# A change to a kernel

A Trainium2 kernel in raw Bass for eight cores. Each change is traced through the code before it is run; then its result is given, and at the end why.

## The inputs

From the reference program:

~~~python
kernel_name = 'mk_hybrid_d1_jaxref_1024_02ed6e'
~~~

The reference program's inputs, by name, type and shape, before any split over the cores:

~~~text
L0_attn_a_x: float32 [16, 2048, 1024]
L0_attn_a_Wq: float32 [1024, 1024]
L0_attn_a_bq: float32 [1024]
L0_attn_a_Wk: float32 [1024, 1024]
L0_attn_a_bk: float32 [1024]
L0_attn_a_Wv: float32 [1024, 1024]
L0_attn_a_bv: float32 [1024]
L0_attn_a_Wo: float32 [1024, 1024]
L0_attn_b_Wq: float32 [1024, 1024]
L0_attn_b_Wk: float32 [1024, 1024]
L0_attn_b_Wv: float32 [1024, 1024]
L0_attn_b_Wo: float32 [1024, 1024]
L0_attn_b_bo: float32 [1024]
L0_ffn_Wp1: float32 [1024, 128]
L0_ffn_bp1: float32 [128]
L0_ffn_Wp2: float32 [128, 8]
L0_ffn_bp2: float32 [8]
L0_ffn_W1: float32 [8, 1024, 2048]
L0_ffn_b1: float32 [8, 2048]
L0_ffn_W2: float32 [8, 2048, 1024]
L0_ffn_b2: float32 [8, 1024]
L0_ffn_Wo: float32 [1024, 1024]
L0_ffn_bo: float32 [1024]
~~~

## The kernel

This version passes the check below. Parts that the changes do not touch are left out, as marked.

~~~python
import numpy as np
from contextlib import ExitStack
import concourse.bass as bass
import concourse.mybir as mybir
from concourse.bass_utils import run_bass_kernel_spmd
from concourse.bass_core_rust import IndirectOffsetOnAxis
F32 = mybir.dt.float32
BF16 = mybir.dt.bfloat16
I32 = mybir.dt.int32
ALU = mybir.AluOpType
AX = mybir.AxisListType
AF = mybir.ActivationFunctionType
B, S, D = 16, 2048, 1024
H, HD = 16, 64
NSEQ = 2
NT = S // 128
NG = S // 512
# ... lines 18 to 22 left out
SCALE_B = float(64 ** -0.25)
# ... lines 24 to 28 left out
SEMS = (
# ... lines 30 to 37 left out
    "lna",
# ... lines 39 to 41 left out
    "tr",
    "tra",
# ... lines 44 to 51 left out
    "ones",
    "wks", "wr0", "wr1",
    "vmm",
    "vev",
    "qmh",
    "qmm",
    "qev",
    "st",
    "ex",
    "pvh",
    "pv",
    "nev",
    "nrm",
    "omh",
    "om",
    "res",
    "xl",
    "rl0", "rl1", "rl2", "rl3", "bo3",
    "rpe",
    "rac",
    "rdv",
    "rpl",
# ... lines 74 to 80 stand in the diff
    "rev",
    "prep",
    "padd",
    "bq_",
    "bk_",
    "bv_",
    "qsm",
    "qex",
    "qn",
    "qt",
    "qte",
    "kst",
    "kex",
    "vcp",
    "ks",
    "ksd",
    "ctx",
    "cne",
    "att",
    "aev",
    "az",
)
class Table:
# ... lines 104 to 110 left out
    def N(self, sem, key=None, by=1):
        self.n[sem] = self.n.get(sem, 0) + by
        if key is not None:
            self.at[sem, key] = self.n[sem]
        return by
    def V(self, sem, key):
        return self.at[sem, key] if self.known else self.at.get((sem, key), 1)
    def last(self, sem):
        return self.n[sem]
def emit(nc, T):
    N, V, last = T.N, T.V, T.last
# ... lines 122 to 138 left out
    sm = {name: es.enter_context(nc.semaphore(name)) for name in SEMS}
# ... lines 140 to 209 left out
    def layer(n, w1, w2, wo, h, xnT, rs, bo, xn, xt, more):
# ... lines 211 to 216 left out
        f.xnT = [put(xnT[i], f"f_xnT{n}{i}", [128, NCH, 512], BF16) for i in range(2)]
# ... lines 218 to 220 left out
        f.xt = put(xt, f"f_xt{n}", [128, 8, D])
        f.r1 = put(more, f"r1_{n}", [128, 4])
        return f
    F_ = {1: layer(1, (0, 64), (136, 48), 32, 96, (152, 112), 120, 128, 132, 160, 192),
          3: layer(3, (0, 64), (32, 48), 96, 128, (120, 112), 144, 152, 156, 160, 192)}
    def router_place(tag, off, off_w):
# ... lines 227 to 238 left out
        r.lg = sb(f"lg_{tag}", [128, NEXP])
# ... lines 240 to 252 left out
    b_xne = put(44, "b_xne", [128, D], BF16)
    b_xn = put(152, "b_xn", [128, 2, D], BF16)
    b_xnT = put(156, "b_xnT", [128, 2, NCH, 128], BF16)
    qsub = put(160, "qsub", [128, D])
    eq = sb("eq", [128, 2, D], BF16)
# ... lines 258 to 266 left out
    mx16 = sb("mx16", [128, H])
    sm16 = sb("sm16", [128, H])
    kk = sb("kk", [128, 2, NCH])
    rk = sb("rk", [128, 2, NCH])
    def extra(j):
        return (j - 9) // 2 if j in (9, 11, 13, 15) else None
    def b_slot(k):
        return (k + 4) % 6
    wide = [es.enter_context(nc.psum_tensor(f"wide{i}", [128, 2, 512], F32)) for i in range(2)]
    bank = [es.enter_context(nc.psum_tensor(f"bank{i}", [128, 512], F32)) for i in range(4, 8)]
    half = [wide[0][:, 0, :], wide[0][:, 1, :], wide[1][:, 0, :], wide[1][:, 1, :]] + [b[:] for b in bank]
    def flip(i):
        return half[i].bitcast(BF16).rearrange("p (c t) -> p c t", c=NCH)
# ... lines 280 to 290 left out
    def stats_at(s, ci):
        t0 = 4 if s == 0 else 8
        tt = flip_at(s, ci)
        return ([t0, t0 + 1] if ci == 0 else []) + ([tt + 2] if tt is not None and tt + 2 < NT else [])
# ... lines 295 to 298 left out
    def ln_sem(s, t):
        return "lnv" if s == 1 and t < 8 else "lna"
    def pool_init(g):
# ... lines 302 to 305 left out
        for b in range(NG):
            g.wait_ge(sm["const"], last("const"))
            g.memset(poff[32 * b:32 * b + 32, :], float(512 * b)).then_inc(sm["const"], N("const"))
        g.wait_ge(sm["const"], last("const"))
# ... lines 310 to 313 left out
        g.wait_ge(sm["const"], last("const"))
        g.iota(pos[:], pattern=[[1, 512]], base=0, channel_multiplier=0, allow_small_or_imprecise_dtypes=True)
        g.wait_ge(sm["const"], last("const"))
# ... lines 317 to 321 left out
        g.wait_ge(sm["const"], last("const"))
# ... lines 323 to 338 left out
        g.memset(lnk[:], float(-np.log(SCALE_B)))
# ... lines 340 to 345 left out
    def pool_rstd(g, key):
# ... lines 347 to 349 left out
        g.wait_ge(sm["lnr"], last("lnr"))
        g.tensor_tensor(rn[:, i, 0:1], rn[:, i, 0:1], mhalf[:, 0:1], ALU.pow).then_inc(sm["lnr"], N("lnr"))
        g.wait_ge(sm["lnr"], last("lnr"))
# ... lines 353 to 359 left out
    def pool_attn_a(g, n):
        for s in range(NSEQ):
# ... lines 362 to 366 left out
            for g_ in range(NG):
                if s == 1 and g_ == 1:
                    pool_router_ones(g, 1, 0)
                for c in range(NCH):
# ... lines 371 to 378 left out
                    if s == 0 and c == 7:
                        if g_ == 0:
                            load_w(g, n, "wq", w_q, dr["aWqT"])
                        elif g_ == 1:
# ... lines 383 to 385 left out
                        elif g_ == 2:
# ... lines 387 to 395 left out
            if s == 1:
                g.wait_ge(sm["rdv"], V("rdv", (1, 0, "idx")))
# ... lines 398 to 425 left out
    def gather_w1(g, n, s, cs):
        for c in cs:
            g.indirect_dma_start(F_[n].w1[s][:, c, :], None, dr["fW1"][:],
# ... lines 429 to 433 left out
    def gather_w2(g, n, s, cs):
        for c in cs:
            if c >= 8:
                g.wait_ge(sm[f"g2{c % 8}"], V(f"g2{c % 8}", (n, s, c - 8)))
            g.indirect_dma_start(F_[n].w2[s][c // 8][:, c % 8, :], None, dr["fW2"][:],
# ... lines 439 to 446 left out
    def pool_router(g, n, s):
        r = R_[n, s]
        g.wait_ge(sm["rdv"], V("rdv", (n, s, "var")))
        g.tensor_tensor(r.var[:], r.var[:], mhalf[:, 0:1], ALU.pow).then_inc(sm["rpl"], N("rpl", (n, s, "rstd")))
    def pool_ffn(g, n):
        f = F_[n]
# ... lines 453 to 458 left out
        for G in range(2 * NG):
# ... lines 460 to 464 left out
            elif n == 1:
# ... lines 466 to 470 left out
            for tl in range(4):
# ... lines 472 to 475 left out
                g.tensor_add(f.xt[:, k % 8, :], f.xt[:, k % 8, :], f.bo[:]).then_inc(sm["padd"], N("padd", (n, k)))
            if G == 1:
                pool_router(g, n, 1)
                g.wait_ge(sm["rdv"], V("rdv", (n, 1, "idx")))
# ... lines 480 to 492 left out
    def pool_attn_b(g, n):
        nj = NSEQ * NT
        for k in range(nj - 5, nj):
            stored(g, (1, k))
        g.memset(cn[:], 0.0).then_inc(sm["az"], N("az", (n, "cn")))
        for j in range(nj):
# ... lines 499 to 502 left out
            g.wait_ge(sm["lna"], V("lna", (n, j)))
# ... lines 504 to 509 left out
            g.wait_ge(sm["qsm"], V("qsm", (n, j, "rec")))
            if j > 1:
                g.wait_ge(sm["qt"], V("qt", (n, j - 2)))
            g.tensor_tensor(qn_[:, j % 2, :].rearrange("p (h d) -> p h d", h=H),
                            eq[:, j % 2, :].rearrange("p (h d) -> p h d", h=H),
                            sm16[:, :, None].broadcast_to([128, H, HD]), ALU.mult
                            ).then_inc(sm["qn"], N("qn", (n, j)))
            if j + 2 < nj:
                pool_rstd(g, (n, j + 2))
            if extra(j + 1) is not None:
                pool_rstd(g, (3, extra(j + 1)))
# ... lines 521 to 523 left out
            if i == 0:
                g.wait_ge(sm["rdv"], V("rdv", (3, 0, "idx")))
            if 0 <= i < 4:
                gather_w1(g, 3, 0, range(2 * i, 2 * i + 2))
            elif 4 <= i < 8:
                gather_w2(g, 3, 0, range(2 * i - 8, 2 * i - 6))
            elif i == 8:
                g.wait_ge(sm["bq_"], V("bq_", (n, nj - 1, 1)))
# ... lines 532 to 541 left out
    def store_x(sy, n, key, src, s, t):
        i = stores[0] % 4
        if stores[0] >= 4:
            sy.wait_ge(sm[f"sd{i}"], last(f"sd{i}"))
# ... lines 546 to 548 left out
    def stored(sy, key):
        i = T.at.get(("slot", key), 0)
        sy.wait_ge(sm[f"sd{i}"], V(f"sd{i}", key))
    def all_stored(sy):
        for i in range(4):
            sy.wait_ge(sm[f"sd{i}"], last(f"sd{i}"))
# ... lines 555 to 560 left out
    def store_o(sy, s, t):
        sy.wait_ge(sm["res"], V("res", (0, s, t, 1)))
# ... lines 563 to 573 left out
    def sp_attn_a(sy, n):
        sy.dma_start(bq_c[:], dr["abq_fm"][:]).then_inc(sm["bq"], N("bq", n, 16))
        sy.dma_start(bk_c[:], dr["abk_fm"][:]).then_inc(sm["bk"], N("bk", n, 16))
        for t in range(NT):
            if t > 3:
                sy.wait_ge(sm["lna"], V("lna", (n, 0, t - 4)))
# ... lines 580 to 583 left out
        for s in range(NSEQ):
            for t in range(12):
                if t > 0:
                    stored(sy, (0, s, t - 1))
                elif s == 0:
                    sy.wait_ge(sm["lna"], V("lna", (n, 0, 12)))
                load_o(sy, s, t)
                for r in (2 * (t - 8), 2 * (t - 8) + 1):
                    if t >= 8 and s == 0:
                        if r > 0:
                            sy.wait_ge(sm["lnv"], V("lnv", (n, 1, r - 1)))
                        else:
                            sy.wait_ge(sm["lna"], V("lna", (n, 0, 13)))
                        load_kv(sy, 1, r)
                    elif t >= 8 and r < 4:
# ... lines 599 to 602 left out
            if s == 0:
# ... lines 604 to 610 left out
                stored(sy, (0, s, 11))
# ... lines 612 to 615 left out
                stored(sy, (0, s, 12))
                load_o(sy, s, 15)
                store_o(sy, s, 13)
                stored(sy, (0, s, 13))
# ... lines 620 to 625 left out
                for t in range(10, NT):
                    sy.wait_ge(sm["lna"], V("lna", (n, 1, t - 2)))
                    load_kv(sy, 1, t)
                sy.wait_ge(sm["lna"], V("lna", (n, 1, NT - 2)))
            else:
                stored(sy, (0, s, 11))
# ... lines 632 to 634 left out
                for k in range(4):
                    load_x(sy, 1, (1, k), f"ld{k + 4}", F_[1].xt[:, k, :], 0, k)
# ... lines 637 to 641 left out
    def flip_x(sy, n, k):
        f = F_[n]
        sy.wait_ge(sm["lna"], V("lna", (n, k)))
        sy.dma_start_transpose(f.xnT[k // 4 % 2][:, :, k % 4 * 128:(k % 4 + 1) * 128], f.xn[:, k % 2, :]
                               ).then_inc(sm[f"xt{k % 4}"], N(f"xt{k % 4}", (n, k), 16))
    def f_ld(k):
        return f"ld{(k + 4) % 8}"
    def sp_ffn(sy, n):
        f = F_[n]
# ... lines 651 to 653 left out
        else:
            sy.wait_ge(sm["lna"], V("lna", (2, NSEQ * NT - 1)))
        sy.dma_start(f.bo[:], dr["fbo"][0:1, :].partition_broadcast(128)).then_inc(sm["bo3"], N("bo3", n, 16))
        nk = NSEQ * NT
        for k in range(0 if n == 3 else 4, 8):
            load_x(sy, n, (n, k), f_ld(k), f.xt[:, k % 8, :], k // NT, k % NT)
        load_router(sy, n, 1)
        for k in range(4, 8):
            flip_x(sy, n, k)
        for k in range(nk):
            sy.wait_ge(sm["res"], V("res", (n, k, 1)))
            store_x(sy, n, (n, k), f.xt[:, k % 8, :], k // NT, k % NT)
            if k + 8 < nk:
                stored(sy, (n, k))
                load_x(sy, n, (n, k + 8), f_ld(k + 8), f.xt[:, k % 8, :], (k + 8) // NT, (k + 8) % NT)
            if k % 4 == 3:
                for kk in range(k + 5, min(k + 9, nk)):
                    flip_x(sy, n, kk)
            if k == nk - 5 and n == 1:
                sy.wait_ge(sm["rdv"], V("rdv", (n, 1, "idx")))
                sy.dma_start(bbo_bc[:], dr["bbo"][0:1, :].partition_broadcast(128)).then_inc(sm["bo"], N("bo", 2, 16))
                sy.wait_ge(sm["hm"], V("hm", (n, 2 * NG - 1, NFC - 1)))
                for j in range(2):
                    load_b(sy, 2, j)
# ... lines 678 to 693 stand in the diff
                    sy.wait_ge(sm["lna"], V("lna", (3, e - 1)))
                stored(sy, (n, e))
                load_x(sy, 3, (3, "pre", e), "ldp", b_xe[:], 0, e)
            if k == NT:
                stored(sy, (n, NT - 1))
                load_router(sy, 3, 0)
    def sp_program(sy):
        sp_attn_a(sy, 0)
        sp_ffn(sy, 1)
        sp_attn_b(sy, 2)
        sp_ffn(sy, 3)
        all_stored(sy)
    def pe_flip(t, src, bk, sem, key):
        for c in range(NCH):
            ins = t.transpose(flip(bk)[:, c, :], src[:, c * 128:(c + 1) * 128], ident[:])
        ins.then_inc(sm[sem], N(sem, key))
    def slot_x(s, g_):
        return ring5[(3 * s + g_) % 5]
    def slot_q(s, g_):
        return ring5[(3 * s + 4 + g_) % 5]
    def pe_a_flip(t, n, s, tt):
        t.wait_ge(sm["lna"], V("lna", (n, s, tt)))
        if tt > 1 and ln_sem(s, tt - 2) == "lna":
            t.wait_ge(sm["tra"], V("tra", (n, s, tt - 2)))
        elif s > 0:
            t.wait_ge(sm["res"], V("res", (n, 0, NT - 1, tt % 2)))
            t.wait_ge(sm["trd"], V("trd", (n, s, 7)))
        pe_flip(t, xn_of[0 if s else tt % 2][:], 6 + tt % 2, "tr", (n, s, tt))
    def pe_early_flip(t, sem_key):
        t.wait_ge(sm["lnv"], V("lnv", sem_key))
        pe_flip(t, a_xn[:], 6, "tr", sem_key)
    def pe_router(t, n, s, step, bk):
# ... lines 726 to 730 left out
        elif step == 1:
            t.wait_ge(sm["rdv"], V("rdv", (n, s, "sq")))
            ins = t.matmul(half[bk][:, 8:16], r.ones[:], r.xq[:], start=True, stop=True)
        elif step == 2:
            t.wait_ge(sm["rdv"], V("rdv", (n, s, "xl")))
# ... lines 736 to 739 left out
        else:
            t.wait_ge(sm["rdv"], V("rdv", (n, s, "gcb")))
# ... lines 742 to 777 left out
    def pe_last_out(t, n, s, u):
        if u == 0:
            t.wait_ge(sm["nrm"], V("nrm", (s, NG * NCH - 1)))
        else:
            uu = (NG - 1) * 8 + u - 2
            t.wait_ge(sm["res"], V("res", (n, s, uu // 2, uu % 2)))
# ... lines 784 to 786 left out
    def pe_v(t, n, s, i, after):
        g_, tl, hf = i // 8, i // 2 % 4, i % 2
        if after is not None:
# ... lines 790 to 798 left out
    def pe_attn_a(t, n, s):
# ... lines 800 to 811 left out
        for g_ in range(NG):
            if ln_sem(s, g_ * 4 + 3) == "lna":
                t.wait_ge(sm["tra"], V("tra", (n, s, g_ * 4 + 3)))
            for c in range(NCH):
# ... lines 816 to 821 left out
                if tt is not None:
# ... lines 823 to 830 left out
        for j, i in enumerate(vo):
            if s == 1 and j < 2:
                continue
            if s == 1 and j == 2:
                t.wait_ge(sm["rdv"], V("rdv", (1, 0, "idx")))
# ... lines 836 to 851 left out
        def value_halves(i, rg):
            hp, kc = i // 16 % 8, i % 16
            if rg != turn[0]:
                t.wait_ge(sm["pvh"], last("pvh"))
# ... lines 856 to 878 left out
        def query_half(qg, r, k):
# ... lines 880 to 882 left out
            if k == 8:
                t.wait_ge(sm["qmh"], last("qmh"))
# ... lines 885 to 890 left out
        def out_half(qg, r, k):
# ... lines 892 to 894 left out
            if k == 0:
# ... lines 896 to 898 left out
                else:
                    u = (qg - 1) * 8 + r - 1
                    t.wait_ge(sm["res"], V("res", (n, s, u // 2, u % 2)))
            if k in (7, 15):
                t.wait_ge(sm["omh"], last("omh"))
# ... lines 904 to 928 left out
        for i in range(n_st):
            kc = i % 16
            if i + 2 >= n_st:
                t.wait_ge(sm["ex"], V("ex", (s, i)))
                between(i)
                for j in ([i - 1] if kc == 14 else [i - 1, i]):
                    values_whole(j)
                continue
            held = {0: [], 1: [], 2: [], 3: [i - 3, i - 2], 4: [i - 2, i - 1], 15: [i - 1, i]}.get(kc, [i - 1])
            if kc > 3:
                value_halves(held[0], turn[0])
            if kc == 4:
                value_halves(held[1], turn[0])
            t.wait_ge(sm["ex"], V("ex", (s, i)))
            if kc == 15:
                value_halves(held[1], turn[0])
            scores(i + 2)
            between(i)
            if kc == 2:
                value_halves(i - 2, turn[0])
                value_halves(i - 1, turn[0])
            for j in held:
                value_halves(j, 1 - turn[0])
            if held:
                turn[0] = 1 - turn[0]
    def pe_hidden(t, n, G, fc):
# ... lines 955 to 961 stand in the diff
            else:
                for k in range(G * 4, G * 4 + 4):
                    t.wait_ge(sm[f"xt{k % 4}"], V(f"xt{k % 4}", (n, k)))
        if fc > 1 or G > 0:
            t.wait_ge(sm["hev"], V("hev", (n, G, fc - 2) if fc > 1 else (n, G - 1, NFC - 2 + fc)))
        for c in range(NCH):
            if fc == 0 and G % NG == 0:
                t.wait_ge(sm[f"g1{c}"], V(f"g1{c}", (n, s)))
            ins = t.matmul(half[fc % 2], f.w1[s][:, c, fc * 128:(fc + 1) * 128], f.xnT[G % 2][:, c, :],
                           start=(c == 0), stop=(c == NCH - 1))
        ins.then_inc(sm["hm"], N("hm", (n, G, fc)))
    def pe_ffn(t, n, done):
        f = F_[n]
        for G in range(2 * NG):
            s = G // NG
            for fc in range(done if G == 0 else 0, NFC):
                pe_hidden(t, n, G, fc)
                if G == 0 and n == 1 and 4 <= fc < 12:
                    pe_last_out(t, 0, 1, fc - 4)
            for jc in range(NCH):
                if jc > 1 or G > 0:
                    t.wait_ge(sm["rev"], V("rev", (n, G, jc - 2) if jc > 1 else (n, G - 1, NCH - 2 + jc)))
                for fc in range(NFC):
                    if jc == 0:
                        t.wait_ge(sm["hev"], V("hev", (n, G, fc)))
                        if G % NG == 0:
                            t.wait_ge(sm[f"g2{fc % 8}"], V(f"g2{fc % 8}", (n, s, fc)))
                    ins = t.matmul(half[2 + jc % 2], f.w2[s][fc // 8][:, fc % 8, jc * 128:(jc + 1) * 128], f.h[:, fc, :],
                                   start=(fc == 0), stop=(fc == NFC - 1))
                ins.then_inc(sm["rm"], N("rm", (n, G, jc)))
                if G == 1 and jc % 2 == 0:
# ... lines 993 to 1001 stand in the diff
                if G > 0 or u > 1:
                    t.wait_ge(sm["res"], V("res", (n, k - 1, hf)))
                if G == 1 and u == 0:
                    t.wait_ge(sm["rdv"], V("rdv", (n, 1, "lg")))
                for jc in range(NCH):
                    if u == 0:
                        t.wait_ge(sm["rev"], V("rev", (n, G, jc)))
                        if G == 0 and jc % 4 == 0:
                            t.wait_ge(sm[f"wo{jc // 4}"], V(f"wo{jc // 4}", n))
# ... lines 1011 to 1021 stand in the diff
        att8 = half[4].rearrange("p (c t) -> p c t", c=NCH)
        ks8 = half[4][:, 0:16].rearrange("p (c b) -> p c b", c=NCH)
        def proj(j, w, wname, b0, sem):
            for hf in range(2):
                for cc in range(NCH):
                    if j == 0 and cc % 4 == 0:
                        t.wait_ge(sm[f"{wname}{cc // 4}"], V(f"{wname}{cc // 4}", n))
                    ins = t.matmul(half[b0 + hf], b_xnT[:, j % 2, cc, :], w[:, cc, hf * 512:(hf + 1) * 512],
                                   start=(cc == 0), stop=(cc == NCH - 1))
                ins.then_inc(sm[sem], N(sem, (n, j, hf)))
        def attend(j, b):
            u = j % NT * 2 + b
            if u == 0:
                return
            t.wait_ge(sm["cne"], V("cne", (n, j, b)))
            if b == 0:
                t.wait_ge(sm["qte"], V("qte", (n, j)))
                t.wait_ge(sm["ksd"], V("ksd", (n, j, "rd")))
            elif u > 1:
                t.wait_ge(sm["aev"], V("aev", (n, j, 0)))
            else:
                t.wait_ge(sm["qte"], V("qte", (n, j)))
                t.wait_ge(sm["ksd"], V("ksd", (n, j, "rd")))
            for c in range(NCH):
                ins = t.matmul(att8[:, c, :], cn[:, b, c, :], qts[:, j % 2, c, b * 64:(b + 1) * 64],
                               start=(c == 0), stop=(c == NCH - 1), skip_group_check=True)
            ins.then_inc(sm["att"], N("att", (n, j, b)))
        def context(j, b):
            u = j % NT * 2 + b
            if u == 2 * NT - 1:
                return
            r = slice(b * 64, b * 64 + 64)
            if b == 0:
                t.wait_ge(sm["vcp"], V("vcp", (n, j, 1)))
            if u == 0 and j > 0:
                t.wait_ge(sm["cne"], V("cne", (n, j - 1, 1)))
            for c in range(NCH):
                ins = t.matmul(C[c // 4][:, c % 4, :], kp[r, j % 2, c * 128:(c + 1) * 128],
                               vb[r, j % 2, c * 128:(c + 1) * 128], start=(u == 0 and c % 4 == 0), stop=True,
                               skip_group_check=True, tile_position=(b * 64, 0))
            ins.then_inc(sm["ctx"], N("ctx", (n, j, b)))
# ... lines 1063 to 1069 stand in the diff
            if p >= 0:
                t.wait_ge(sm["qn"], V("qn", (n, p)))
                pe_flip(t, qn_[:, p % 2, :], 5, "qt", (n, p))
                t.wait_ge(sm["kst"], V("kst", (n, p, "out")))
                if p > 0:
                    t.wait_ge(sm["aev"], V("aev", (n, p - 1, 1)))
                for c in range(NCH):
                    ins = t.matmul(ks8[:, c, :], kp[:, p % 2, c * 128:(c + 1) * 128], mask2[:],
                                   start=(c == 0), stop=(c == NCH - 1), skip_group_check=True)
                ins.then_inc(sm["ks"], N("ks", (n, p)))
            if j < nj:
                if j > 1:
                    t.wait_ge(sm["res"], V("res", (n, j - 2, 1)))
                proj(j, x_k, "wk", 6, "bk_")
            else:
                pe_hidden(t, 3, 0, 0)
                pe_hidden(t, 3, 0, 1)
# ... lines 1087 to 1096 stand in the diff
                t.wait_ge(sm["qsm"], V("qsm", (n, j, "sub")))
                proj(j, x_v, "wv", 0, "bv_")
            else:
                pe_hidden(t, 3, 0, 2)
                pe_hidden(t, 3, 0, 3)
# ... lines 1102 to 1115 stand in the diff
            if p >= 0:
                if j < nj:
                    t.wait_ge(sm["kst"], V("kst", (n, j, "out")))
                t.wait_ge(sm["aev"], V("aev", (n, p, 1)))
                if p % NT == 0:
                    t.wait_ge(sm["az"], V("az", (n, p)))
                for hf in range(2):
                    for c in range(NCH):
                        if p == 0 and c % 4 == 0:
                            t.wait_ge(sm[f"wo{c // 4}"], V(f"wo{c // 4}", n))
                        ins = t.matmul(half[6 + hf], af[:, p % 2, c, :], x_o[:, c, hf * 512:(hf + 1) * 512],
                                       start=(c == 0), stop=(c == NCH - 1))
                    ins.then_inc(sm["om"], N("om", (n, p, hf)))
    def pe_program(t):
        t.wait_ge(sm["const"], V("const", "first"))
        t.matmul(half[0][:, 0:1], frow[:], one1[0:1, :], start=True, stop=True).then_inc(sm["frq"], N("frq", "col"))
        for s in range(NSEQ):
            pe_attn_a(t, 0, s)
        pe_ffn(t, 1, 0)
        pe_attn_b(t, 2)
        pe_ffn(t, 3, 6)
    def dve_tables(v, part):
        def step(ins, key=None):
            ins.then_inc(sm["tab"], N("tab", key))
            v.wait_ge(sm["tab"], last("tab"))
# ... lines 1141 to 1159 left out
    def dve_stats(v, key, x, ld, ldkey):
# ... lines 1161 to 1165 left out
        v.wait_ge(sm["lns"], last("lns"))
        v.bn_aggr(mv[:, i, :], st6[:, i % 8, :, :]).then_inc(sm["lns"], N("lns", key))
    def dve_early(v, key, prev, ld, ldkey):
        dve_stats(v, key, x_buf[1], ld, ldkey)
        if prev:
            v.wait_ge(sm["tr"], V("tr", prev))
# ... lines 1172 to 1175 left out
    def dve_early_out(v, key, dst):
        v.wait_ge(sm["tr"], V("tr", key))
        v.tensor_copy(dst, flip(6)).then_inc(sm["trd"], N("trd", key))
# ... lines 1179 to 1181 left out
    def dve_rotate(v, key, psem, bk, dst):
# ... lines 1183 to 1186 left out
        v.wait_ge(sm["rope"], last("rope"))
# ... lines 1188 to 1190 left out
    def dve_rotate_own(v, key, dst):
# ... lines 1192 to 1194 left out
        v.wait_ge(sm["shf"], last("shf"))
        v.tensor_tensor(rt2_a, rt2_a, sin_t[:, g_ * 512:(g_ + 1) * 512], ALU.mult
                        ).then_inc(sm["rope"], N("rope", (key, "t2")))
        v.wait_ge(sm["rope"], last("rope"))
# ... lines 1199 to 1202 left out
    def dve_residual(v, s, u, bk):
# ... lines 1204 to 1209 left out
        v.tensor_tensor(x, x, half[bk], ALU.add).then_inc(sm["res"], N("res", (0, s, tt, hf)))
# ... lines 1211 to 1217 left out
    def dve_attn_a(v, n, s):
# ... lines 1219 to 1231 left out
        for g_ in range(NG):
            sl = slice(g_ * 512, (g_ + 1) * 512)
            for c in range(NCH):
# ... lines 1235 to 1239 left out
                if s == 1 and (g_, c) in ((1, 2), (1, 7), (2, 4), (3, 3)):
                    dve_router(v, 1, 0, ((1, 2), (1, 7), (2, 4), (3, 3)).index((g_, c)), 4)
# ... lines 1242 to 1254 left out
        def normalize(i):
            dst = slot_q(s, i // 8)[:, i % 8, :]
            v.wait_ge(sm["nev"], last("nev"))
            v.tensor_copy(pv_s[0:64, :], pv_x[64:128, 0, :])
            v.tensor_copy(pv_s[64:128, :], pv_x[0:64, 1, :]).then_inc(sm["nrm"], N("nrm"))
            v.wait_ge(sm["nrm"], last("nrm"))
            v.reciprocal(pv_s[:], pv_s[:]).then_inc(sm["nrm"], N("nrm"))
            v.wait_ge(sm["nrm"], last("nrm"))
# ... lines 1263 to 1274 left out
        for i in range(NG * NCH + 1):
            qg, r = i // 8, i % 8
            if i > 0:
# ... lines 1278 to 1286 left out
                if early is not None:
                    dve_early_out(v, (n, 1, early) if s == 0 else (1, early),
                                  slot_x(1, early // 4)[:, :, early % 4 * 128:(early % 4 + 1) * 128] if s == 0 else
                                  F_[1].xnT[0][:, :, early * 128:(early + 1) * 128])
# ... lines 1291 to 1293 left out
            elif qg == NG - 1 and r < 4:
                dve_early(v, (1, r), (1, r - 1) if r > 0 else (n, 1, NT - 1), "ldp", (1, "pre", r))
    def dve_router(v, n, s, part, bk):
        r = R_[n, s]
        def step(ins, key=None):
            ins.then_inc(sm["rdv"], N("rdv", key and (n, s, key)))
            v.wait_ge(sm["rdv"], last("rdv"))
        if part != 2:
            v.wait_ge(sm["rpe"], V("rpe", (n, s, part)))
        if part == 0:
            step(v.reduce_sum(r.mean[:], half[bk][:, 0:8], axis=AX.X), "sum")
            step(v.tensor_scalar_mul(r.mean[:], r.mean[:], 1.0 / D))
            step(v.tensor_scalar(r.xl[:], r.xl[:], r.mean[:], None, ALU.subtract))
            step(v.tensor_mul(r.xq[:], r.xl[:], r.xl[:]), "sq")
        elif part == 1:
            step(v.reduce_sum(r.var[:], half[bk][:, 8:16], axis=AX.X), "sum2")
            step(v.tensor_scalar(r.var[:], r.var[:], 1.0 / D, EPS_LN, ALU.mult, ALU.add), "var")
            v.wait_ge(sm["rpl"], V("rpl", (n, s, "rstd")))
            step(v.tensor_scalar(r.xl[:], r.xl[:], r.var[:], None, ALU.mult), "xl")
        elif part == 2:
            v.wait_ge(sm["rac"], V("rac", (n, s)))
            step(v.tensor_copy(r.gateb[:], r.gate[:].broadcast_to([128, 128])), "gcb")
        else:
            v.wait_ge(sm["rl3"], V("rl3", (n, s)))
            step(v.tensor_add(r.lg[:], half[bk][:, 24:32], r.bp2[:]), "lg")
            step(v.reduce_max(r.mx[:], r.lg[:], axis=AX.X))
            step(v.tensor_scalar(r.oh[:], r.lg[:], r.mx[:], None, ALU.is_ge))
            step(v.tensor_mul(r.oh[:], r.oh[:], rev8[:]))
            step(v.reduce_max(r.sel[:], r.oh[:], axis=AX.X))
            step(v.tensor_scalar(r.sel[:], r.sel[:], -1.0, float(NEXP), ALU.mult, ALU.add))
            v.tensor_scalar_mul(r.base[:, 0:1], r.sel[:], float(D))
            v.tensor_scalar_mul(r.base[:, 1:2], r.sel[:], float(FF))
            step(v.tensor_scalar_mul(r.base[:, 2:3], r.sel[:], 128.0))
            v.tensor_scalar(idxw1[:, s, :], grid[:, 0:NCH], r.base[:, 0:1], None, ALU.add)
            v.tensor_scalar(idxw2[:, s, :], grid[:], r.base[:, 1:2], None, ALU.add)
            step(v.tensor_scalar(idxb[:, s:s + 1], grid[:, 0:1], r.base[:, 2:3], None, ALU.add), "idx")
    def dve_ffn(v, n):
        f = F_[n]
# ... lines 1332 to 1336 left out
        for G in range(2 * NG):
            for tl in range(4):
                k = G * 4 + tl
                if G + 1 < 2 * NG:
                    dve_stats(v, (n, k + 4), f.xt[:, (k + 4) % 8, :], f_ld(k + 4), (n, k + 4))
                if G > 0:
                    v.wait_ge(sm["lna"], V("lna", (n, k)))
# ... lines 1344 to 1348 left out
                v.wait_ge(sm["prep"], last("prep"))
                x = f.xt[:, k % 8, :]
                v.tensor_scalar(x, x, f.r1[:, tl:tl + 1], rn[:, i, 1:2], ALU.mult, ALU.add
                                ).then_inc(sm["prep"], N("prep", (n, k)))
            if G == 1:
                for tl in range(4):
                    dve_router(v, n, 1, tl, 4)
# ... lines 1356 to 1358 left out
            for u in range(8):
                k, hf = G * 4 + u // 2, u % 2
                x = f.xt[:, k % 8, hf * 512:(hf + 1) * 512]
                v.wait_ge(sm["padd"], V("padd", (n, k)))
                v.wait_ge(sm["om"], V("om", (n, k, hf)))
                v.scalar_tensor_tensor(x, half[4 + hf], 0.3, x, ALU.mult, ALU.add
                                       ).then_inc(sm["res"], N("res", (n, k, hf)))
    def dve_attn_b(v, n):
        nj = NSEQ * NT
        ks8 = half[4][:, 0:16].rearrange("p (c b) -> p c b", c=NCH)
        qv = wide[0][:].rearrange("p a (h d) -> p (a h) d", d=HD)
        q3 = qsub[:].rearrange("p (h d) -> p h d", h=H)
        kps = [half[6], half[7]]
        def residual(j):
            v.wait_ge(sm["padd"], V("padd", (n, j)))
            for hf in range(2):
                x = b_xt[:, b_slot(j), hf * 512:(hf + 1) * 512]
                v.wait_ge(sm["om"], V("om", (n, j, hf)))
                v.tensor_tensor(x, x, half[6 + hf], ALU.add).then_inc(sm["res"], N("res", (n, j, hf)))
        stored(v, (1, nj - 8))
        stored(v, (1, nj - 6))
        for j in range(nj + 2):
# ... lines 1381 to 1386 stand in the diff
                v.wait_ge(sm["ksd"], last("ksd"))
                v.wait_ge(sm["ks"], V("ks", (n, p)))
                v.tensor_tensor(kk[:, 1, :], kk[:, 0, :], ks8[:, :, 0], ALU.add).then_inc(sm["ksd"], N("ksd"))
                v.wait_ge(sm["ksd"], last("ksd"))
                v.reciprocal(rk[:], kk[:]).then_inc(sm["ksd"], N("ksd"))
                v.wait_ge(sm["ksd"], last("ksd"))
                v.tensor_tensor(kk[:, 0, :], kk[:, 0, :], ks8[:, :, 1], ALU.add
                                ).then_inc(sm["ksd"], N("ksd", (n, p, "rd")))
                v.wait_ge(sm["qt"], V("qt", (n, p)))
                for b in range(2):
                    ins = v.tensor_tensor(qts[:, p % 2, :, b * 64:(b + 1) * 64], flip(5)[:, :, b * 64:(b + 1) * 64],
# ... lines 1398 to 1405 stand in the diff
                for hf in range(2):
# ... lines 1407 to 1421 stand in the diff
                        stored(v, (1, k))
                for hf in range(2):
# ... lines 1424 to 1429 stand in the diff
            e = extra(j + 1)
            if e is not None:
                dve_stats(v, (3, e), b_xe[:], "ldp", (3, "pre", e))
    def dve_program(v):
        for s in range(NSEQ):
            dve_attn_a(v, 0, s)
        dve_ffn(v, 1)
        dve_attn_b(v, 2)
        dve_ffn(v, 3)
    def act_sines(a):
        a.wait_ge(sm["tab"], V("tab", "ang"))
        a.activation(tsh[:], ang[:], AF.Sin, scale=0.5).then_inc(sm["sin"], N("sin", "half"))
        a.activation(tcs[:, 1, :], ang[:], AF.Sin).then_inc(sm["sin"], N("sin", "sin"))
    def act_tables(a, b):
        for i in (2 * b, 2 * b + 1):
            a.wait_ge(sm["frq"], V("frq", i))
            a.copy((cos_t, sin_t)[i % 2][:, b * 512:(b + 1) * 512], half[4 + i % 2]
                   ).then_inc(sm["sin"], N("sin", i))
    def act_ln(a, key, x, dst):
        i = place(key)
        a.wait_ge(sm["lnr"], V("lnr", key))
        a.activation(dst, x, AF.Identity, bias=rn[:, i, 1:2], scale=rn[:, i, 0:1]
                     ).then_inc(sm["lna"], N("lna", key))
    def act_router(a, n, s, bk):
# ... lines 1454 to 1456 left out
        a.activation(r.gate[:], half[bk][:, 16:17], AF.Gelu, bias=r.bp1[:]).then_inc(sm["rac"], N("rac", (n, s)))
    def act_attn_a(a, n, s):
        def tile(tt):
            if s > 0 or tt > 1:
                a.wait_ge(sm["tr"], V("tr", (n, s, tt - 1 if s else tt - 2)))
            act_ln(a, (n, s, tt), x_buf[ln_buf(s, tt)], xn_of[0 if s else tt % 2][:])
        def flip_out(tt):
            a.wait_ge(sm["tr"], V("tr", (n, s, tt)))
            a.copy(slot_x(s, tt // 4)[:, :, tt % 4 * 128:(tt % 4 + 1) * 128], flip(6 + tt % 2)
                   ).then_inc(sm["tra"], N("tra", (n, s, tt)))
# ... lines 1467 to 1476 left out
        if s == 0:
            tile(0)
            for tt in range(4):
                if tt < 3:
                    tile(tt + 1)
                flip_out(tt)
# ... lines 1483 to 1486 left out
        for g_ in range(NG):
            for c in range(NCH):
# ... lines 1489 to 1492 left out
                if tt is not None:
                    flip_out(tt)
# ... lines 1495 to 1500 left out
        for i in range(NG * NCH * NT):
# ... lines 1502 to 1504 left out
            a.activation(e_of[i % 5], wide[i % 2][:].rearrange("p a b -> p (a b)"), AF.Exp, scale=INV_SCALE_A
                         ).then_inc(sm["ex"], N("ex", (s, i)))
    def act_hidden(a, n, G, fc):
        s = G // NG
        a.wait_ge(sm["hm"], V("hm", (n, G, fc)))
        a.activation(F_[n].h[:, fc, :], half[fc % 2], AF.Gelu, bias=b1f[:, s, fc:fc + 1]
                     ).then_inc(sm["hev"], N("hev", (n, G, fc)))
    def act_ffn(a, n, done):
        f = F_[n]
        def tile(k):
            if k > 5:
                a.wait_ge(sm[f"xt{(k - 2) % 4}"], V(f"xt{(k - 2) % 4}", (n, k - 2)))
            act_ln(a, (n, k), f.xt[:, k % 8, :], f.xn[:, k % 2, :])
        for G in range(2 * NG):
# ... lines 1519 to 1525 left out
                if fc in (7, 15) and 0 < G < 2 * NG - 1:
                    tile((G + 1) * 4 + fc // 8)
            if G % NG == 0:
                a.wait_ge(sm["gb2"], V("gb2", (n, s)))
            if G > 0:
                a.wait_ge(sm["om"], V("om", (n, G * 4 - 1, 1)))
            for jc in range(NCH):
                a.wait_ge(sm["rm"], V("rm", (n, G, jc)))
                a.activation(f.rs[:, jc, :], half[2 + jc % 2], AF.Identity, bias=b2f[:, s, jc:jc + 1]
                             ).then_inc(sm["rev"], N("rev", (n, G, jc)))
                if G == 0:
                    if jc == 1:
                        tile(4)
                        tile(5)
                    if jc in (4, 5):
                        tile(jc + 2)
                elif G + 1 < 2 * NG:
                    if jc in (2, 4):
                        tile((G + 1) * 4 + jc // 2 + 1)
                    if G == 1 and jc == 4:
                        act_router(a, n, 1, 4)
                elif n == 1 and jc in (3, 5):
# ... lines 1548 to 1563 stand in the diff
            pj, pb = (j, 0) if b else (j - 1, 1)
            a.wait_ge(sm["ctx"], V("ctx", (n, pj, pb)))
            if j % NT * 2 + b > 2 or j >= NT:
                a.wait_ge(sm["att"], V("att", (n, j - 1, b) if (j - 1) % NT * 2 + b > 0 else (n, j - 2, b)))
            else:
                a.wait_ge(sm["az"], V("az", (n, "cn")))
            for hh in range(2):
                r = slice(hh * 64, hh * 64 + 64)
                ins = a.copy(cn[r, b, :, r], wide[1][r, :, :].rearrange("p a (c e) -> p (a c) e", c=4)[:, :, r])
            ins.then_inc(sm["cne"], N("cne", (n, j, b)))
        def attention_out(j, b):
            if j % NT * 2 + b == 0:
                return
            a.wait_ge(sm["att"], V("att", (n, j, b)))
# ... lines 1578 to 1584 stand in the diff
                a.wait_ge(sm["gb1"], V("gb1", (3, 0)))
                act_hidden(a, 3, 0, 0)
                act_hidden(a, 3, 0, 1)
# ... lines 1588 to 1606 stand in the diff
                else:
# ... lines 1608 to 1613 stand in the diff
                for hf in range(2):
                    a.wait_ge(sm["bv_"], V("bv_", (n, j, hf)))
                    a.copy(vb[:, j % 2, hf * 512:(hf + 1) * 512], half[hf]).then_inc(sm["vcp"], N("vcp", (n, j, hf)))
# ... lines 1617 to 1634 stand in the diff
                act_hidden(a, 3, 0, 5)
    def act_program(a):
        for s in range(NSEQ):
            act_attn_a(a, 0, s)
        act_ffn(a, 1, 0)
        act_attn_b(a, 2)
        act_ffn(a, 3, 6)
    with nc.Block() as block:
        @block.tensor
        def _(e):
            pe_program(e)
        @block.vector
        def _(e):
            dve_program(e)
        @block.scalar
        def _(e):
            act_program(e)
        @block.gpsimd
        def _(e):
            pool_program(e)
        @block.sync
        def _(e):
# ... lines 1657 to 1686 left out
def kernel(**inputs):
# ... lines 1688 to 1691 left out
    res = run_bass_kernel_spmd(nc, in_maps, core_ids=list(range(ncores)))
    out = np.empty((B, S, D), dtype=np.float32)
    for core in range(ncores):
        out[core * NSEQ:(core + 1) * NSEQ] = np.asarray(res.results[core]["yout"]).reshape(NSEQ, S, D)
    return out
~~~

## The check

Each version is built for the chip and then run in the instruction-level simulator with its race detector on. The run must end, and the outputs must be finite and agree with the reference within bounds. A version can fail by a data race, a semaphore race, a deadlock, NaN or inf, wrong values, a read of memory that it has not written, or a refusal by the build. The simulator fills memory that was never written with NaN and refuses most reads of bytes that still belong to an earlier tile.

## Change 1, to the kernel above

~~~diff
--- before.py
+++ after.py
@@ -74,7 +74,7 @@
     "g10", "g11", "g12", "g13", "g14", "g15", "g16", "g17",
     "g20", "g21", "g22", "g23", "g24", "g25", "g26", "g27",
     "gb1", "gb2",
-    "xt0", "xt1", "xt2", "xt3",
+    "xt0", "xt1", "xt2", "xt3", "xe0", "xe1", "xe2", "xe3",
     "hm",
     "hev",
     "rm",
@@ -678,16 +678,36 @@
                 sy.wait_ge(sm["rm"], V("rm", (n, 2 * NG - 1, NCH - 1)))
                 for j in range(2, 6):
                     load_b(sy, 2, j)
+                for j in range(2):
+                    flip_b(sy, 2, j)
     def load_b(sy, n, j):
         load_x(sy, n, (n, j), f"ld{b_slot(j)}", b_xt[:, b_slot(j), :], j // NT, j % NT)
+    def flip_b(sy, n, j):
+        sy.wait_ge(sm["lna"], V("lna", (n, j)))
+        if j > 1:
+            sy.wait_ge(sm["bv_"], V("bv_", (n, j - 2, 1)))
+        sy.dma_start_transpose(b_xnT[:, j % 2, :, :], b_xn[:, j % 2, :]
+                               ).then_inc(sm[f"xt{j % 4}"], N(f"xt{j % 4}", (n, j), 16))
+    def flip_e(sy, e):
+        sy.wait_ge(sm["lna"], V("lna", (3, e)))
+        sy.dma_start_transpose(F_[3].xnT[0][:, :, e * 128:(e + 1) * 128], b_xne[:]
+                               ).then_inc(sm[f"xe{e}"], N(f"xe{e}", (3, e), 16))
     def sp_attn_b(sy, n):
         nk = NSEQ * NT
-        for k in range(nk):
+        for j in range(1, nk + 2):
+            k = j - 2
+            if 1 < j + 1 < nk:
+                flip_b(sy, n, j + 1)
+            if k < 0:
+                continue
             sy.wait_ge(sm["res"], V("res", (n, k, 1)))
             store_x(sy, n, (n, k), b_xt[:, b_slot(k), :], k // NT, k % NT)
             if k + 6 < nk:
                 stored(sy, (n, k))
                 load_b(sy, n, k + 6)
+            e = extra(j)
+            if e is not None:
+                flip_e(sy, e)
             e = extra(k + 3)
             if e is not None:
                 if e > 0:
@@ -955,7 +975,8 @@
         f, s = F_[n], G // NG
         if fc == 0:
             if G == 0 and n == 3:
-                t.wait_ge(sm["tra"], V("tra", (3, 3)))
+                for e in range(4):
+                    t.wait_ge(sm[f"xe{e}"], V(f"xe{e}", (3, e)))
                 t.wait_ge(sm["vcp"], V("vcp", (2, NSEQ * NT - 1, 1)))
             elif G == 0:
                 t.wait_ge(sm["trd"], V("trd", (n, 3)))
@@ -993,9 +1014,6 @@
                     if jc == 0:
                         t.wait_ge(sm["res"], V("res", (n, 3, 0)))
                     pe_router(t, n, 1, jc // 2, 4)
-            if G == 2 * NG - 1 and n == 1:
-                t.wait_ge(sm["res"], V("res", (0, 1, NT - 1, 1)))
-                b_flip(t, 2, 0)
             for u in range(8):
                 tl, hf = u // 2, u % 2
                 k = G * 4 + tl
@@ -1011,11 +1029,6 @@
                     ins = t.matmul(half[4 + hf], f.rs[:, jc, tl * 128:(tl + 1) * 128],
                                    f.wo[:, jc, hf * 512:(hf + 1) * 512], start=(jc == 0), stop=(jc == NCH - 1))
                 ins.then_inc(sm["om"], N("om", (n, k, hf)))
-    def b_flip(t, n, j):
-        t.wait_ge(sm["lna"], V("lna", (n, j)))
-        if j > 1:
-            t.wait_ge(sm["qte"], V("qte", (n, j - 2)))
-        pe_flip(t, b_xn[:, j % 2, :], 6 if j == 0 else 5, "tr", (n, j))
     def pe_attn_b(t, n):
         nj = NSEQ * NT
         C = [wide[1][:, 0, :].rearrange("p (c e) -> p c e", c=4), wide[1][:, 1, :].rearrange("p (c e) -> p c e", c=4)]
@@ -1063,7 +1076,7 @@
         for j in range(nj + 1):
             p = j - 1
             if j < nj:
-                t.wait_ge(sm["tra"], V("tra", (n, j)))
+                t.wait_ge(sm[f"xt{j % 4}"], V(f"xt{j % 4}", (n, j)))
                 if j > 0:
                     t.wait_ge(sm["vcp"], V("vcp", (n, j - 1, 1)))
                 proj(j, x_q, "wq", 0, "bq_")
@@ -1087,10 +1100,7 @@
             if p >= 0:
                 attend(p, 0)
                 context(p, 0)
-            e, step = extra(j), j - NT - 3
-            if e is not None:
-                t.wait_ge(sm["lna"], V("lna", (3, e)))
-                pe_flip(t, b_xne[:], 5, "tr", (3, e))
+            step = j - NT - 3
             if 0 <= step < 4:
                 pe_router(t, 3, 0, step, 5)
             if j < nj:
@@ -1102,14 +1112,6 @@
             if p >= 0:
                 attend(p, 1)
                 context(p, 1)
-            if e is not None:
-                t.wait_ge(sm["tra"], V("tra", (3, e)))
-            if step == 2:
-                t.wait_ge(sm["rac"], V("rac", (3, 0)))
-            elif 0 <= step < 4:
-                t.wait_ge(sm["rdv"], V("rdv", (3, 0, ("sum", "sum2", "", "lg")[step])))
-            if j + 1 < nj:
-                b_flip(t, n, j + 1)
             if j == nj:
                 pe_hidden(t, 3, 0, 4)
                 pe_hidden(t, 3, 0, 5)
@@ -1381,6 +1383,9 @@
             p = j - 1
             if j >= 2:
                 residual(j - 2)
+            if j < nj:
+                v.wait_ge(sm["bq_"], V("bq_", (n, j, 1)))
+                v.reduce_max(mx16[:], qv, axis=AX.X).then_inc(sm["qsm"], N("qsm"))
             if 0 <= p < nj:
                 if p % NT == 0:
                     v.memset(kk[:, 0, :], EPS_B / SCALE_B).then_inc(sm["ksd"], N("ksd"))
@@ -1398,8 +1403,6 @@
                                           rk[:, b, :][:, :, None].broadcast_to([128, NCH, 64]), ALU.mult)
                 ins.then_inc(sm["qte"], N("qte", (n, p)))
             if j < nj:
-                v.wait_ge(sm["bq_"], V("bq_", (n, j, 1)))
-                v.reduce_max(mx16[:], qv, axis=AX.X).then_inc(sm["qsm"], N("qsm"))
                 v.wait_ge(sm["qsm"], last("qsm"))
                 v.tensor_tensor(q3, qv, mx16[:, :, None].broadcast_to([128, H, HD]), ALU.subtract
                                 ).then_inc(sm["qsm"], N("qsm", (n, j, "sub")))
@@ -1407,15 +1410,6 @@
                     v.wait_ge(sm["bk_"], V("bk_", (n, j, hf)))
                     v.tensor_scalar_min(kmin[:, hf * 512:(hf + 1) * 512], kps[hf], 0.0
                                         ).then_inc(sm["kst"], N("kst", (n, j, "min")))
-                if j - NT in (3, 4, 5, 6):
-                    dve_router(v, 3, 0, j - NT - 3, 5)
-                v.wait_ge(sm["qex"], V("qex", (n, j)))
-                if j > 0:
-                    v.wait_ge(sm["qn"], V("qn", (n, j - 1)))
-                v.reduce_sum(sm16[:], eq[:, j % 2, :].rearrange("p (h d) -> p h d", h=H), axis=AX.X
-                             ).then_inc(sm["qsm"], N("qsm"))
-                v.wait_ge(sm["qsm"], last("qsm"))
-                v.reciprocal(sm16[:], sm16[:]).then_inc(sm["qsm"], N("qsm", (n, j, "rec")))
                 v.wait_ge(sm["kex"], V("kex", (n, j)))
                 if j == 0:
                     for k in range(nj - 4, nj):
@@ -1424,6 +1418,15 @@
                     sl = slice(hf * 512, (hf + 1) * 512)
                     ins = v.scalar_tensor_tensor(kp[:, j % 2, sl], kps[hf], 0.0, ek[:, sl], ALU.max, ALU.add)
                 ins.then_inc(sm["kst"], N("kst", (n, j, "out")))
+                v.wait_ge(sm["qex"], V("qex", (n, j)))
+                if j > 0:
+                    v.wait_ge(sm["qn"], V("qn", (n, j - 1)))
+                v.reduce_sum(sm16[:], eq[:, j % 2, :].rearrange("p (h d) -> p h d", h=H), axis=AX.X
+                             ).then_inc(sm["qsm"], N("qsm"))
+                v.wait_ge(sm["qsm"], last("qsm"))
+                v.reciprocal(sm16[:], sm16[:]).then_inc(sm["qsm"], N("qsm", (n, j, "rec")))
+                if j - NT in (3, 4, 5, 6):
+                    dve_router(v, 3, 0, j - NT - 3, 5)
             i = j + 2
             if i < nj:
                 dve_stats(v, (n, i), b_xt[:, b_slot(i), :], f"ld{b_slot(i)}", (n, i))
@@ -1548,16 +1551,11 @@
                     act_b_ln(a, 2, jc // 2 - 1)
     def act_b_ln(a, n, j):
         if j > 1:
-            a.wait_ge(sm["tr"], V("tr", (n, j - 2)))
+            a.wait_ge(sm[f"xt{(j - 2) % 4}"], V(f"xt{(j - 2) % 4}", (n, j - 2)))
         act_ln(a, (n, j), b_xt[:, b_slot(j), :], b_xn[:, j % 2, :])
     def act_attn_b(a, n):
         nj = NSEQ * NT
         att8 = half[4].rearrange("p (c t) -> p c t", c=NCH)
-        def flip_out(j):
-            a.wait_ge(sm["tr"], V("tr", (n, j)))
-            if j > 1:
-                a.wait_ge(sm["bv_"], V("bv_", (n, j - 2, 1)))
-            a.copy(b_xnT[:, j % 2, :, :], flip(6 if j == 0 else 5)).then_inc(sm["tra"], N("tra", (n, j)))
         def context_out(j, b):
             if j % NT * 2 + b == 0:
                 return
@@ -1578,7 +1576,6 @@
             if j > 1:
                 a.wait_ge(sm["om"], V("om", (n, j - 2, 1)))
             a.copy(af[:, j % 2, :, b * 64:(b + 1) * 64], att8).then_inc(sm["aev"], N("aev", (n, j, b)))
-        flip_out(0)
         for j in range(nj + 1):
             p = j - 1
             if j == nj:
@@ -1588,19 +1585,9 @@
             if p >= 0:
                 attention_out(p, 0)
                 context_out(p, 1)
-            e = extra(j)
-            if e is not None:
-                a.wait_ge(sm["tr"], V("tr", (3, e)))
-                a.copy(F_[3].xnT[0][:, :, e * 128:(e + 1) * 128], flip(5)).then_inc(sm["tra"], N("tra", (3, e)))
             if j - NT == 5:
                 act_router(a, 3, 0, 5)
             if j < nj:
-                a.wait_ge(sm["qsm"], V("qsm", (n, j, "sub")))
-                if j > 1:
-                    a.wait_ge(sm["qn"], V("qn", (n, j - 2)))
-                elif j == 0:
-                    stored(a, (1, nj - 7))
-                a.activation(eq[:, j % 2, :], qsub[:], AF.Exp, scale=SCALE_B).then_inc(sm["qex"], N("qex", (n, j)))
                 a.wait_ge(sm["kst"], V("kst", (n, j, "min")))
                 if j > 0:
                     a.wait_ge(sm["kst"], V("kst", (n, j - 1, "out")))
@@ -1608,6 +1595,14 @@
                     for k in range(nj - 4, nj):
                         stored(a, (1, k))
                 a.activation(ek[:], kmin[:], AF.Exp, scale=SCALE_B, bias=lnk[:]).then_inc(sm["kex"], N("kex", (n, j)))
+                a.wait_ge(sm["qsm"], V("qsm", (n, j, "sub")))
+                if j > 1:
+                    a.wait_ge(sm["qn"], V("qn", (n, j - 2)))
+                elif j == 0:
+                    stored(a, (1, nj - 7))
+                a.activation(eq[:, j % 2, :], qsub[:], AF.Exp, scale=SCALE_B).then_inc(sm["qex"], N("qex", (n, j)))
+                if p >= 0:
+                    attention_out(p, 1)
                 if j > 1:
                     a.wait_ge(sm["ks"], V("ks", (n, j - 2)))
                     a.wait_ge(sm["ctx"], V("ctx", (n, j - 2, 1 if (j - 2) % NT < NT - 1 else 0)))
@@ -1617,18 +1612,15 @@
             else:
                 act_hidden(a, 3, 0, 2)
                 act_hidden(a, 3, 0, 3)
-            if p >= 0:
                 attention_out(p, 1)
-                if j < nj and j % NT > 0:
-                    context_out(j, 0)
-            if j + 1 < nj:
-                flip_out(j + 1)
+            if p >= 0 and j < nj and j % NT > 0:
+                context_out(j, 0)
             if j + 2 < nj:
                 act_b_ln(a, n, j + 2)
             e = extra(j + 1)
             if e is not None:
                 if e > 0:
-                    a.wait_ge(sm["tr"], V("tr", (3, e - 1)))
+                    a.wait_ge(sm[f"xe{e - 1}"], V(f"xe{e - 1}", (3, e - 1)))
                 act_ln(a, (3, e), b_xe[:], b_xne[:])
             if j == nj:
                 act_hidden(a, 3, 0, 4)
~~~

### Trace

1. The diff in order.
 - `SEMS`: adds xe0..xe3.
 - `sp_ffn`: after `load_b` 2..5, `flip_b` 0 and 1. New `flip_b` (DMA transpose b_xn slot to b_xnT slot, xt{j%4}) and `flip_e` (b_xne to `F_[3].xnT[0]`, xe{e}).
 - `sp_attn_b`: loop from 1 to nk+1 with k = j-2, `flip_b(j+1)` first, `flip_e` at `extra(j)`.
 - `pe_hidden`: for n=3 G=0 waits xe0..3 instead of tra.
 - PE: `b_flip` is gone (banks 6 and 5), with its waits on lna, qte, and res(0,1,NT-1,1).
 - `pe_attn_b`: waits xt; the flip of b_xne is gone; the end-of-iteration waits on tra, rac and rdv "sum"/"sum2"/"lg" are gone.
 - DVE: `reduce_max` moves to the front; the sm16 sum and reciprocal move behind kst "out"; `dve_router` moves from before "rec" to after it.
 - ACT: `flip_out` is gone; ek before eq; `attention_out(p, 1)` before the vcp copies; waits on xt and xe.

2. `flip_b` buffers. Writes b_xnT[j%2]; its last reader is proj v of j-2, and `sm["bv_"], V("bv_", (n, j - 2, 1))` closes that, since q and k projections precede it on PE. It reads b_xn[j%2] after `lna` (2,j). The next writer, `act_b_ln` j+2, waits xt of j. For j=0, b_xnT at 156 overlaps `F_[1].xnT[0]` (152 to 160), read last by hidden G=6; SP has already waited hm of G=7. Shape is [128, 8, 128] bf16 from [128, 1024], the same form as `flip_x`. The Trainium skill's DMA page requires transposes to come from SP or ACT, to write SBUF and to use a 2-byte type; all hold. Only one transposing stream appears in printed lines, so the corruption warning for two streams is not touched.

3. xt counts. xt0 takes k=28 of layer 1, then j=0, 4, and so on. Could j=4 be in flight with j=0? flip 4 waits lna(4), ACT waited xt(2) before it and xt(0) before lna(2). Each 16 is thus complete before the next on that semaphore. xe{e} gets one increment of 16. No mixed counts.

4. Does SP stall? `flip_b(2,0)` sits at k=27, before stores of k=28..31, and waits lna(2,0) and, for flip 1, lna(2,1). ACT issues these at jc=3 and 5 of G=7, ahead of its rev 7, and om of k=28 waits rev 7. So lna(2,1) cannot need those stores. In the steady loop, SP j=8: flip_b(9) needs lna(9) from ACT iteration 7 and bv_(7,1) from PE iteration 7; then res(6) from DVE iteration 8. PE iteration 9 needs only xt(9). Stats of 10 need load_b(10), k=4, SP iteration 6. No cycle. Last trips j=32, 33 only store 30 and 31.

5. `flip_e`. lna(3,0) comes at the end of ACT iteration 8; SP flips at j=9; ACT iteration 10 waits xe0 before rewriting b_xne. b_xe for e=1 loads after lna(3,0). The target at 120 is layer 1's rs, last read by om(1,31), and SP waited res(1,31,1). Closed.

6. DVE and ACT order. kst "out" of j now no longer waits qn(j-1). kp[j%2] is read by context(j-2,1) in PE iteration j-1; DVE waits bk_(j,1), produced later on PE, and matmuls complete in program order. ek is guarded by kst(j-1,"out"), eq by qn(j-2), sm16 by qn(j-1). `attention_out(p,1)` before vcp(j): attend(p,1) needs cne(p,1), aev(p,0) and, after proj v, sub(j); none needs vcp(j). No deadlock here.

7. The dropped res(0,1,NT-1,1): PE waits later res values in `pe_ffn`, and DVE increments in order. Banks 6 and 7 are clear at j=0.

8. Bank 5 now holds qt and the router. Is qte(p) ordered before qt(p+1)? `attend(p, 0)` or, for u=1, `attend(p, 1)` waits qte(p) inside iteration p+1. That closes the plain qt case.

9. Router on bank 5, step 0 at j=19. PE iteration 19 runs `pe_router(t, 3, 0, step, 5)`; DVE reads it in `step(v.reduce_sum(r.mean[:], half[bk][:, 0:8], axis=AX.X), "sum")`. The next PE write of bank 5 is `pe_flip(t, qn_[:, p % 2, :], 5, "qt", (n, p))`, p=19, in iteration 20; eight 128-column bf16 blocks fill all 2 KiB, so columns 0:8 are overwritten. Formerly PE waited rdv "sum" at the end of iteration 19, and DVE ran the router before "rec". Both are now gone.

10. Which waits still precede that flip on PE? End of iteration 19: om(18) waits kst(19,"out") and aev(18,1). Iteration 20: xt(20), vcp(19,1), then qn(19). DVE iteration 19 is now kst "out", qsm "rec", then `dve_router(v, 3, 0, j - NT - 3, 5)`. So kst "out" and "rec" precede the read. qn(19) waits "rec" only, in the printed lines. xt(20) stems from lna(20), whose stats DVE did in iteration 18. vcp(19,1) hangs on bv_(19) and ACT work that needs at most sub, min and iteration 18 results. res(18,1) would cover the read, as DVE reaches it in iteration 20, but PE waits for it after the flip, before proj k.

11. Could left-out Pool lines order it? A Pool wait for rdv "var" before qn(19) would cycle even in the passing code: "var" needs PE step 1 in iteration 20, which follows the flip waiting qn(19). A bare wait on "sum" there is not printed. For step 1 the cover exists: formerly DVE waited rpl before rec(20), so Pool's rstd precedes qn(20), and "var" follows the "sum2" read.

12. Step 2: `act_router` runs in ACT iteration 21 before vcp(21,1), which PE waits before flip 21; ScalarE is strict FIFO. Closed. Step 3 at j=22: the "lg" read of columns 24:32 comes after rec(22), and the flip of p=22 waits qn(22) only. Open like step 0.

13. Effect. A TensorE write and a VectorE read of bank 5, all quadrants, are unordered. The PSUM page says a semaphore guard must be by bank and quadrant, as concurrent access raises PSUM_COLLISION. In likely timing DVE reads first, because Pool's multiply lies between "rec" and the flip, so values may come out right; a race detector looks at order, not luck.

14. Weighing: DMA transposes, counts and loops hold. The unordered pair is step 0's read against flip 19, with step 3's against flip 22 behind it. The forecast is a data race on bank 5.

Verdict before the run: it fails with a data race (chance of passing: 8 in 100).

### Result

The version failed with a data race.

~~~text
PsumBankConflict: PSUM bank conflict (core 0): PE WRITE(bank5) and the earlier DVE READ(bank5) both use PSUM bank 5, partitions 0-31, and nothing orders them: the earlier instruction is DVE instruction #1698 and engine PE is only synchronized with DVE instructions through #1697.
Prior Instruction I-26289 : DVE TensorReduce out=[dt.float32@rmean_b_168_set:[[1, 128], [1, 1]]] in=[dt.float32@bank5_set:[[512, 128], [1, 8]]] op=AluOpType.add axis=AxisListType.X  update:S[rdv]++1
Current Instruction I-18069 :  PE Matmult out=[dt.bfloat16@bank5_set:[[1024, 128], [1, 128]]] in=[dt.bfloat16@ident_43_set:[[128, 128], [1, 128]], dt.bfloat16@qn__204_set+1024:[[2048, 128], [1, 128]]] start_tensor_calc=True stop_tensor_calc=True is_transpose=True tile_size=(128, 128) tile_position=(0, 0) 
~~~

## Trying a fix

Steps 9 and 10 found this fault: PE's Matmult is the flip of `qn_` into `bank5`, and DVE instruction #1698 is the router's "sum" read of columns 0:8. PE being synchronized only through #1697 fits "rec" as the last ordered point. Step 12 names the same slip at "lg". A repair needs `rdv` waits directly before the flip.

~~~diff
--- before.py
+++ after.py
@@ -1083,4 +1083,6 @@
             if p >= 0:
                 t.wait_ge(sm["qn"], V("qn", (n, p)))
+                if p - NT in (3, 4, 6):
+                    t.wait_ge(sm["rdv"], V("rdv", (3, 0, {3: "sum", 4: "sum2", 6: "lg"}[p - NT])))
                 pe_flip(t, qn_[:, p % 2, :], 5, "qt", (n, p))
                 t.wait_ge(sm["kst"], V("kst", (n, p, "out")))
~~~

Each flip now follows the DVE read of the router columns it overwrites: "sum" before 19, "sum2" before 20, "lg" before 22. Step 2 stays covered through `act_router` and `vcp`. The awaited reads need only PE work of the iteration before, so no cycle shows in printed lines. No count changes. The risk left is a second race that the stopped run hid, in the reordered DVE and ACT work or the new transposes. Chance of passing: 85 in 100.

The patched version passed the check.

The run bears out that the `rdv` waits cure the reported fault at "sum", and it met no conflict at "lg"; the patched version was not run on a chip. The "sum2" wait is likely spare, by step 11's inference about left-out Pool lines; no part was tested alone. "A repair needs `rdv` waits directly before the flip" is false: the end of the PE iteration, where the deleted waits stood, would also do.

## Why change 1 failed

The deciding rule is on the Trainium skill's PSUM page: two engines on one bank and quadrant need an order. Before the change, the read was protected against the flip of `qn_` by PE's end-of-iteration wait and also by the router's place before "rec" and kst "out". By that page an overlap on a chip raises an error and mostly corrupts reads. No wait ruled it out, though Pool's multiply makes overlap less likely; timing was not run.

The trace in hindsight. The forecast of the trace was right, by the true cause. Steps 9 and 10 decided it.

Step 10, "qn(19) waits "rec" only, in the printed lines", is false: lna(19) and qt(17) are printed waits too, and neither covers the read. Step 12, "waits qn(22) only", leaves out xt(23) and vcp(22,1), which PE has already waited for; they do not cover the "lg" read. Step 4, "PE iteration 9 needs only xt(9)", is false: vcp(8,1) is waited before the projection, with no cycle resulting.

Step 6, "kst "out" of j now no longer waits qn(j-1)", holds for DVE's own wait, which now comes later, but the order remains: kst "min" still waits bk_(j), and PE projects k of j only after its wait for qn(j-1).

Step 11 inferred Pool's unseen router position from the old DVE order, soundly. Step 12's second fault, "lg" against flip 22, was not reported; the patched version waits for "lg", so its pass does not show that fault by itself. The pass supports the transpose and loop findings in the simulator.

To carry over. When a reordering moves a PSUM read behind the increment that used to vouch for it, or deletes a wait beside a removed block, find for every shared bank what still orders that read against the next access by another engine to the same bank and quadrant, here a TensorE write.
